# A change to a kernel

A Trainium2 kernel in Tile for eight cores. Each change is traced through the code before it is run; then its result is given, and at the end why.

## The inputs

From the reference program:

~~~python
kernel_name = 'mk_seq_preln_d1_jaxref_r8_f33dcc'
~~~

The reference program's inputs, by name, type and shape, before any split over the cores:

~~~text
L0_attn_X: bfloat16 [1, 2048, 256]
L0_attn_ln_g: bfloat16 [256]
L0_attn_ln_b: bfloat16 [256]
L0_attn_Wq: bfloat16 [256, 256]
L0_attn_bq: bfloat16 [256]
L0_attn_Wk: bfloat16 [256, 256]
L0_attn_bk: bfloat16 [256]
L0_attn_Wv: bfloat16 [256, 256]
L0_attn_bv: bfloat16 [256]
L0_attn_Wo: bfloat16 [256, 256]
L0_attn_bo: bfloat16 [256]
L0_ffn_SU_ug: bfloat16 [256]
L0_ffn_SU_dp: bfloat16 [1024]
L0_ffn_Wscale_ug: bfloat16 [2048]
L0_ffn_Wscale_dp: bfloat16 [256]
L0_ffn_W_up: bfloat16 [1024, 256]
L0_ffn_W_gate: bfloat16 [1024, 256]
L0_ffn_W_down: bfloat16 [256, 1024]
~~~

## The kernel

This version passes the check below.

~~~python
import itertools
import numpy as np
import ml_dtypes
import concourse.bass as bass
from concourse import mybir
dt = mybir.dt
AF = mybir.ActivationFunctionType
ALU = mybir.AluOpType
AX = mybir.AxisListType
BF, F32, I32 = dt.bfloat16, dt.float32, dt.int32
G = [list(range(8))]
NEG = -1.0e9
EPS = 1e-5
MARGIN = 280.0
KEYS = 64
PACE = 40
LMAX = 1e30
def _had(n):
    h = np.array([[1.0]], np.float32)
    while h.shape[0] < n:
        h = np.block([[h, h], [h, -h]])
    return h
def _blk(a):
    return a.reshape(2, 128, 256).transpose(1, 0, 2).reshape(128, 512)
_CW = {}
NC0 = 128 * 3 + 2
def _consts():
    p = np.arange(128)
    tri = np.where(p[:, None] > p[None, :], NEG, 0.0)
    hm = np.zeros((128, 2), np.float32)
    for h in range(2):
        for o in (0, 64):
            hm[o + 16 * h:o + 16 * h + 16, h] = 1.0
            hm[o + 32 + h, h] = 1.0
    half = np.concatenate([np.eye(128)[:, 64 * (r % 2):64 * (r % 2) + 64] for r in range(8)], 1)
    parts = [
        ("ident", np.eye(128)),
        ("tri", tri),
        ("maskq", np.concatenate([tri.T[:, 0:64]] * 2, 1)),
        ("hm", hm),
        ("maskf", tri.T),
        ("H", _blk(_had(256) / 16.0)),
        ("Hp", _had(128)),
        ("Hn", -_had(128)),
        ("half", half),
    ]
    off = 0
    for n, a in parts:
        _CW[n] = (off, off + a.shape[1])
        off += a.shape[1]
    return np.concatenate([a for _, a in parts], 1).astype(np.float32).astype(ml_dtypes.bfloat16)
def input_shard_spec():
    ax = ("core_a", "core_b", "hbm")
    return {
        "L0_attn_Wq": (None, ax),
        "L0_attn_Wk": (None, ax),
        "L0_attn_Wv": (None, ax),
        "L0_attn_bq": (ax,),
        "L0_attn_bk": (ax,),
        "L0_attn_bv": (ax,),
        "L0_ffn_W_up": (ax, None),
        "L0_ffn_W_gate": (ax, None),
        "L0_ffn_W_down": (ax, None),
        "L0_ffn_Wscale_dp": (ax,),
    }
def kernel(tc, ins, outs):
    nc = tc.nc
    V, A, T, P, SY = nc.vector, nc.scalar, nc.tensor, nc.gpsimd, nc.sync
    I = {k.split("_", 1)[1]: v for k, v in ins.items()}
    out = outs[0]
    cdram = nc.inline_tensor(_consts(), name="consts")
    ncw = cdram.shape[1] - 512
    eng = mybir.EngineType
    with (
        tc.tile_pool(name="sb", bufs=1) as sb,
        tc.tile_pool(name="wk", bufs=2) as wk,
        tc.tile_pool(name="pp", bufs=5) as pp,
        tc.tile_pool(name="psS", bufs=2, space=bass.MemoryType.PSUM) as psS,
        tc.tile_pool(name="psA", bufs=1, space=bass.MemoryType.PSUM) as psA,
        tc.tile_pool(name="psM", bufs=3, space=bass.MemoryType.PSUM) as psM,
    ):
        def m(shape, d, name):
            return psM.tile(shape, d, name=name, tag="m")
        def cc(n, a=None, b=None):
            o, e = _CW[n]
            return cst[:, o + (a or 0): (e if b is None else o + b)]
        def gather(*pairs):
            with tc.collective(replica_groups=G, shared_outs=[d for d, _ in pairs], sems=len(pairs)) as cl:
                incs = [cl.remote_dma_broadcast_einops(d, a, remote_sem=r, repeat="R p f -> S p R f")
                        for r, (d, a) in zip(cl.sems, pairs)]
                for r, inc, (d, _) in zip(cl.sems, incs, pairs):
                    cl.wait_inc(r, inc, acquire=[d])
        xs = sb.tile([128, 2, 256], BF, name="xs")
        xr = I["attn_X"][0].rearrange("(c r j) d -> r c j d", c=4, r=8)
        cst = sb.tile([128, ncw], BF, name="cst")
        gb = sb.tile([128, 2, 2], BF, name="gb")
        wraw = sb.tile([128, 3, 2, 32], BF, name="wraw")
        braw = sb.tile([1, 3, 32], BF, name="braw")
        with tc.manual_schedule(engines={eng.SP, eng.Activation}):
            pid = SY.partition_id()
            for t in range(2):
                SY.dma_start(xs[:, t, :], xr[bass.ds(pid, 1), 2 * t:2 * t + 2].rearrange("r c j d -> (r c) j d"))
            A.dma_start(cst[:, 0:NC0], cdram[:, 0:NC0])
            A.dma_start(gb[:, 0, :], I["attn_ln_g"].rearrange("(k p) -> p k", p=128))
            A.dma_start(gb[:, 1, :], I["attn_ln_b"].rearrange("(k p) -> p k", p=128))
            for i, n in ((1, "k"), (0, "q")):
                A.dma_start(wraw[:, i], I[f"attn_W{n}"].rearrange("(k p) c -> p k c", p=128))
            wsu = sb.tile([128, 2, 1], BF, name="wsu")
            wn = sb.tile([128, 2, 256], BF, name="wn")
            wsd = sb.tile([32, 1], BF, name="wsd")
            wd = sb.tile([32, 1024], BF, name="wd")
            su = sb.tile([128, 2], BF, name="su")
            sd = sb.tile([128, 8], BF, name="sd")
            x4 = sb.tile([64, 2, 256], BF, name="x4")
            bob = sb.tile([128, 256], BF, name="bob")
            wo = sb.tile([128, 2, 256], BF, name="wo")
            wqk = sb.tile([128, 2, 128], BF, name="wqk")
            brow = sb.tile([1, 128], BF, name="brow")
            hs = sb.tile([128, 64], BF, name="hs")
            SY.dma_start(wsu[:], I["ffn_Wscale_ug"].rearrange("(g r p) -> p g r", g=2, r=8)[:, :, bass.ds(pid, 1)])
            SY.dma_start(wn[:, 0, :], I["ffn_W_up"][:, :])
            SY.dma_start(wn[:, 1, :], I["ffn_W_gate"][:, :])
            SY.dma_start(wsd[:], I["ffn_Wscale_dp"].rearrange("(p o) -> p o", o=1))
            SY.dma_start(wd[:], I["ffn_W_down"][:, :])
            for i, n in ((1, "k"), (0, "q"), (2, "v")):
                SY.dma_start(braw[:, i, :], I[f"attn_b{n}"].rearrange("(o c) -> o c", o=1))
            SY.dma_start(cst[:, NC0:ncw], cdram[:, NC0:ncw])
            SY.dma_start(wraw[:, 2], I["attn_Wv"].rearrange("(k p) c -> p k c", p=128))
            SY.dma_start(su[:], I["ffn_SU_ug"].rearrange("(k p) -> p k", p=128))
            SY.dma_start(sd[:], I["ffn_SU_dp"].rearrange("(k p) -> p k", p=128))
            SY.dma_start(bob[:], I["attn_bo"].rearrange("(o d) -> o d", o=1).to_broadcast([128, 256]))
            SY.dma_start(x4[:].unsqueeze(1), xr[bass.ds(pid, 1), 2:4].rearrange("r c j d -> j r c d"))
            SY.dma_start(hs[:].unsqueeze(1), cdram[:, ncw:ncw + 512].rearrange("p (r n) -> p r n", r=8)[:, bass.ds(pid, 1), :])
            SY.dma_start(wo[:], I["attn_Wo"].rearrange("(k p) d -> p k d", p=128))
        warm = sb.tile([128, 512], BF, name="warm")
        onesr = sb.tile([1, 128], BF, name="onesr")
        onec = sb.tile([128, 1], BF, name="onec")
        gbf = sb.tile([128, 2, 2], F32, name="gbf")
        bcol = sb.tile([128, 3], F32, name="bcol")
        hmf = sb.tile([128, 2], F32, name="hmf")
        bvb = sb.tile([128, 32], F32, name="bvb")
        nb = sb.tile([128, 2, 256], BF, name="nb")
        xnT = sb.tile([128, 2, 2, 2, 64], BF, name="xnT")
        xa = [sb.tile([128, 8, 2, 64], BF, name=f"xa{c}") for c in range(2)]
        xa23 = sb.tile([128, 8, 2, 2, 64], BF, name="xa23")
        mhalf = sb.tile([128, 1], F32, name="mhalf")
        qT = [sb.tile([128, 512], BF, name=f"qT{c}") for c in range(4)]
        kT = [sb.tile([128, 2, 512], BF, name=f"kT{c}") for c in range(4)]
        va = [sb.tile([128, 4, 2, 32], BF, name=f"va{c}") for c in range(4)]
        cm = [sb.tile([128, 4, 128], BF, name=f"cm{c}") for c in range(4)]
        kz = sb.tile([128, 2, KEYS], BF, name="kz")
        xb01 = sb.tile([128, 256], F32, name="xb01")
        xb = sb.tile([64, 2, 256], F32, name="xb")
        flg = sb.tile([128, 4, 8], F32, name="flg")
        ans = [sb.tile([128, 8, 32], BF, name=f"an{c}") for c in range(4)]
        rcv = [sb.tile([128, 8, 32], BF, name=f"rcv{c}") for c in range(4)]
        fl = sb.tile([128, 2], BF, name="fl")
        flall = sb.tile([128, 8, 2], BF, name="flall")
        wall = sb.tile([128, 8, 768], BF, name="wall")
        oall = {c: sb.tile([128 if c == 0 else 64, 8, 256], BF, name=f"oall{c}") for c in (0, 2)}
        oal = sb.tile([64, 8, 2, 128], BF, name="oal")
        def tok(c, k):
            return xa[c][:, :, k, :] if c < 2 else xa23[:, :, c - 2, k, :]
        def clear(c):
            P.memset(va[c][:], 0.0)
            P.memset(va[c][:, :, :, 16:17], 1.0)
            P.memset(cm[c][:], 0.0)
        mvs = [sb.tile([128, 2], F32, name=f"mv{t}") for t in range(2)]
        rss = [sb.tile([128, 1], F32, name=f"rs{t}") for t in range(2)]
        def stats(t):
            st = wk.tile([128, 6], F32, name="st")
            V.bn_stats(st[:], xs[:, t, :])
            V.bn_aggr(mvs[t][:], st[:])
            ve = wk.tile([128, 1], F32, name="ve")
            V.tensor_scalar(ve[:], mvs[t][:, 1:2], 1.0 + EPS, EPS * EPS, ALU.mult, ALU.add)
            P.tensor_tensor(rss[t][:], ve[:], mhalf[:], ALU.pow)
        def normed(t):
            V.tensor_scalar(nb[:, t, :], xs[:, t, :], mvs[t][:, 0:1], rss[t][:], ALU.subtract, ALU.mult)
            if t == 0:
                V.tensor_copy(gbf[:], gb[:])
            else:
                biases()
            pt = m([128, 2, 2, 64], BF, "pt")
            for k in range(2):
                T.transpose(pt[:, k].rearrange("p c n -> p (c n)"), nb[:, t, 128 * k:128 * k + 128], cc("ident"))
            return pt
        def own(t, pt):
            for k in range(2):
                V.tensor_scalar(xnT[:, t, :, k, :], pt[:, k], gbf[:, 0, k:k + 1], gbf[:, 1, k:k + 1], ALU.mult, ALU.add)
            if t == 0:
                with tc.collective(replica_groups=G, shared_outs=[xa[0][:], xa[1][:]], sems=2) as cl:
                    for c in range(2):
                        inc = cl.remote_dma_broadcast_einops(
                            xa[c][:].rearrange("p R k n -> p R (k n)"), xnT[:, 0, c].rearrange("p k n -> p (k n)"),
                            remote_sem=cl.sems[c], repeat="R p f -> S p R f")
                    for c in range(2):
                        cl.wait_inc(cl.sems[c], inc, acquire=[xa[c][:]])
            else:
                gather((xa23[:].rearrange("p R c k n -> p R (c k n)"), xnT[:, 1].rearrange("p c k n -> p (c k n)")))
        def biases():
            pb_ = m([128, 33], F32, "pbias")
            T.matmul(pb_[:, 0:1], lhsT=brow[:], rhs=onesr[:, 0:1], start=True, stop=True)
            T.matmul(pb_[:, 1:33], lhsT=onesr[:], rhs=braw[:, 2, :], start=True, stop=True)
            V.tensor_copy(bcol[:, 0:1], pb_[:, 0:1])
            V.tensor_scalar(bcol[:, 1:3], hmf[:], pb_[:, 0:1], None, ALU.mult)
            V.tensor_copy(bvb[:], pb_[:, 1:33])
        def proj(c):
            p = m([128, 512], F32, "pj")
            for k in range(2):
                T.matmul(p[:], lhsT=wqk[:, k, :], rhs=tok(c, k), start=k == 0, stop=k == 1)
            return p
        def evac_k(c, p):
            masked(kT[c][0:64], p[64:128], 512)
        def masked(dst, src, n):
            V.scalar_tensor_tensor(dst, src.unsqueeze(1).to_broadcast([64, 2, n]), bcol[64:128, 0:1],
                                   hmf[64:128].unsqueeze(2).to_broadcast([64, 2, n]), ALU.add, ALU.mult)
        def evac_q(c, p):
            V.tensor_scalar(qT[c][:], p[:], bcol[:, 0:1], None, ALU.add)
        def proj_max(c):
            mx = wk.tile([128, 4, 2], F32, name="mx")
            pm = m([128, 4, 2, KEYS], F32, "pm")
            for j in range(4):
                T.matmul(pm[:, j], lhsT=qT[c][:, 128 * j:128 * j + 128], rhs=kz[:], start=True, stop=True)
            V.tensor_reduce(mx[:], pm[:], axis=AX.X, op=ALU.max)
            set_shift(c, mx)
        def set_shift(c, mx):
            V.tensor_scalar(cm[c][:, :, 32:34], mx[:], -1.0, -MARGIN, ALU.mult, ALU.add)
        def first_chunk(pt1):
            half = [slice(0, 256), slice(256, 512)]
            p = [m([128, 256], F32, f"p0{e}") for e in range(2)]
            for e in range(2):
                for k in range(2):
                    T.matmul(p[e][:], lhsT=wqk[:, k, :], rhs=xa[0][:, 4 * e:4 * e + 4, k, :], start=k == 0, stop=k == 1)
            masked(kz[0:64], p[0][64:128, 0:KEYS], KEYS)
            V.tensor_scalar(qT[0][:, half[0]], p[0][:], bcol[:, 0:1], None, ALU.add)
            A.activation(qT[0][:, half[1]], p[1][:], AF.Identity, bias=bcol[:, 0:1])
            own(1, pt1)
            clear(1)
            ph1 = prep_hup()
            A.copy(suf[:], su[:])
            for h in range(2):
                evac_k0(p, 0, h)
            pm = [psS.tile([128, 256], F32, name=f"pm0{e}", tag="S") for e in range(2)]
            mx = [wk.tile([128, 2, 2], F32, name=f"mx0{e}") for e in range(2)]
            for j in range(4):
                o = pm[j // 2][:, 128 * (j % 2):128 * (j % 2) + 128]
                T.matmul(o, lhsT=qT[0][:, 128 * j:128 * j + 128], rhs=kz[:].rearrange("p h n -> p (h n)"), start=True, stop=j > 0)
                if j == 0:
                    T.matmul(o, lhsT=cc("ident"), rhs=cc("maskq"), start=False, stop=True)
            p1 = proj(1)
            for e in range(2):
                V.tensor_reduce(mx[e][:], pm[e][:].rearrange("p (j h n) -> p j h n", j=2, h=2), axis=AX.X, op=ALU.max)
                V.tensor_scalar(cm[0][:, 2 * e:2 * e + 2, 32:34], mx[e][:], -1.0, -MARGIN, ALU.mult, ALU.add)
            evac_k0(p, 1, 0)
            A.activation(qT[1][:], p1[:], AF.Identity, bias=bcol[:, 0:1])
            evac_k0(p, 1, 1)
            for e in range(2):
                ps = psS.tile([128, 256], F32, name=f"ps0{e}", tag="S")
                for j in range(2):
                    T.matmul(ps[:, 128 * j:128 * j + 128], lhsT=cm[0][:, 2 * e + j, :], rhs=cc("ident"), start=True, stop=True)
                V.tensor_copy(qT[0][32:64, half[e]], ps[32:64])
            return p1, ph1
        def evac_k0(p, e, h):
            A.activation(kT[0][0:64, h, 256 * e:256 * e + 256], p[e][64:128], AF.Identity,
                         bias=bcol[64:128, 1 + h:2 + h], scale=hmf[64:128, h:h + 1])
        def proj_shift(c):
            ps = m([128, 4, 128], F32, "ps")
            for j in range(4):
                T.matmul(ps[:, j, :], lhsT=cm[c][:, j, :], rhs=cc("ident"), start=True, stop=True)
            pf = ps[32:64].rearrange("p j n -> p (j n)")
            V.tensor_copy(qT[c][32:64], pf)
            shifted.add(c)
        def project(c):
            for k in range(2):
                yield 262, 0
                if k == 0:
                    p = m([128, 512], F32, "pj")
                T.matmul(p[:], lhsT=wqk[:, k, :], rhs=tok(c, k), start=k == 0, stop=k == 1)
            evac_q(c, p)
            yield from values(c)
            yield 270, 1
            proj_max(c)
            yield 270, 2
            proj_shift(c)
            yield 0, 1
            evac_k(c, p)
            keyed.add(c)
        def values(c):
            for j in range(4):
                if j % 2 == 0:
                    yield 210, 0
                if j == 0:
                    pv = m([128, 4, 32], F32, "pv")
                for e in range(2):
                    po = pv[64 * e:64 * e + 64, j, :]
                    for k in range(2):
                        T.matmul(po, lhsT=tok(c, k)[:, 2 * j + e, :],
                                 rhs=wraw[:, 2, k, :], start=k == 0, stop=k == 1)
            V.tensor_tensor(va[c][:, :, :, 0:16], pv[:].rearrange("p j (h r) -> p j h r", h=2),
                            bvb[:].rearrange("p (h r) -> p h r", h=2).unsqueeze(1).to_broadcast([128, 4, 2, 16]), ALU.add)
        accs, Ss, prs, done = {}, {}, {}, {}
        shifted, keyed = {0}, {0, 1}
        def span(c, kb):
            return max(0, 128 * (kb - 4 * c))
        def parts(c, kb):
            if kb == 4 * c + 2:
                return [(kb, 256, 256), (kb + 1, 384, 128)]
            return [(kb, span(c, kb), span(c, kb))]
        def first(c, kb):
            return min(p[2] for p in parts(c, kb))
        def scores(c, kb):
            assert c in shifted
            S = Ss[c, kb] = psS.tile([128, 2, 512], F32, name="S", tag="S")
            for b, q0, o in parts(c, kb):
                kc, kj = b // 4, b % 4
                assert kc in keyed
                if c == 0 and kb == 0:
                    for e in (0, 256):
                        for h in range(2):
                            T.matmul(S[:, h, e:e + 256], lhsT=kT[0][:, h, 0:128], rhs=qT[0][:, e:e + 256], start=True, stop=True)
                    continue
                for h in range(2):
                    T.matmul(S[:, h, o:o + 512 - q0], lhsT=kT[kc][:, h, 128 * kj:128 * kj + 128], rhs=qT[c][:, q0:512],
                             start=True, stop=kb != 14)
                    if kb == 14:
                        T.matmul(S[:, h, o:o + 128], lhsT=cc("ident"), rhs=cc("tri"), start=False, stop=True)
        def exps(c, kb):
            o = first(c, kb)
            pr = prs[c, kb] = pp.tile([128, 2, 512], BF, name="pr")
            A.activation(pr[:, :, o:512], Ss.pop((c, kb))[:, :, o:512], AF.Exp, scale=0.25)
            if 4 * c <= kb < 14:
                n = len(parts(c, kb))
                v = pr[:, :, o:o + 128 * n].rearrange("p h (b i) -> p h b i", b=n)
                P.affine_select(out=v, in_=v, pattern=[[0, 2], [0, n], [1, 128]],
                                compare_op=ALU.is_ge, fill=zero, base=0, channel_multiplier=-1)
        def av(c, kb):
            if kb == 0:
                accs[c] = psA.tile([128, 4, 2, 17], F32, name="acc", tag="acc")
                T.matmul(accs[c][:].rearrange("p j h r -> p (j h r)"), lhsT=warm[:, 0:128], rhs=warm[:, 0:136], start=True, stop=True)
            pr = prs.pop((c, kb))
            for b, q0, o in parts(c, kb):
                for j in range(q0 // 128, 4):
                    for h in range(2):
                        T.matmul(accs[c][:, j, h, :], lhsT=pr[:, h, o - q0 + 128 * j:o - q0 + 128 * j + 128], rhs=va[b // 4][:, b % 4, h, 0:17],
                                 start=False, stop=True, skip_group_check=True)
            done[c] = done.get(c, 0) + 1
            if done[c] == 4 * c + 3:
                rl = wk.tile([128, 4, 2], F32, name="rl")
                V.reciprocal(rl[:], accs[c][:, :, :, 16])
                for e in range(2):
                    V.tensor_tensor(ans[c][:].rearrange("p (j e) (h r) -> p j e h r", e=2, h=2)[:, :, e], accs[c][:, :, :, 0:16],
                                    rl[:].unsqueeze(3).to_broadcast([128, 4, 2, 16]), ALU.mult)
                V.tensor_scalar(flg[:, c].rearrange("p (s h) -> p s h", h=2), accs[c][:, :, :, 16], LMAX, None, ALU.is_le)
                send(c)
        def send(c):
            with tc.collective(replica_groups=G, shared_outs=[rcv[c][:]], sems=1) as cl:
                (r,) = cl.sems
                inc = cl.remote_dma_broadcast_einops(rcv[c][:], ans[c][:], remote_sem=r, rearrange="R p S f -> S p R f")
                cl.wait_inc(r, inc, acquire=[rcv[c][:]])
        def own_flags():
            V.tensor_reduce(fl[:, 0:1], flg[:].rearrange("p c s -> p (c s)"), axis=AX.X, op=ALU.min)
            V.tensor_copy(fl[:, 1:2], fl[:, 0:1])
        wsuf = sb.tile([128, 2, 1], F32, name="wsuf")
        suf = sb.tile([128, 2], F32, name="suf")
        wdf = sb.tile([32, 1], F32, name="wdf")
        wsc = sb.tile([128, 2, 256], BF, name="wsc")
        wds = sb.tile([32, 1024], BF, name="wds")
        wT = sb.tile([128, 2, 256], BF, name="wT")
        wdt = sb.tile([128, 8, 32], BF, name="wdt")
        mine = sb.tile([128, 768], BF, name="mine")
        def prep_scale():
            A.copy(wsuf[:], wsu[:])
            for g in range(2):
                A.activation(wsc[:, g, :], wn[:, g, :], AF.Copy, scale=wsuf[:, g, :])
            A.mul(wdf[:], wsd[:], 1.0 / 32)
            A.activation(wds[:], wd[:], AF.Copy, scale=wdf[:])
        def prep_up():
            pw = m([128, 2, 2, 128], BF, "pw")
            for k in range(2):
                for g in range(2):
                    T.transpose(pw[:, k, g, :], wsc[:, g, 128 * k:128 * k + 128], cc("ident"))
            V.tensor_copy(wT[:], pw[:].rearrange("p k g n -> p k (g n)"))
        def prep_down():
            pd = m([128, 8, 32], BF, "pd")
            for j in range(8):
                T.transpose(pd[:, j, :], wds[:, 128 * j:128 * j + 128], cc("ident")[0:32, 0:32])
            V.tensor_copy(wdt[:], pd[:])
        def prep_hup():
            ph1 = psA.tile([128, 2, 256], F32, name="ph1", tag="acc")
            for k in range(2):
                for j in range(2):
                    T.matmul(ph1[:, k, :], lhsT=cc("H", 256 * j + 128 * k, 256 * j + 128 * k + 128), rhs=wT[:, j, :],
                             start=j == 0, stop=j == 1)
            return ph1
        def evac_hup(ph1):
            for k in range(2):
                V.tensor_scalar(mine[:, 256 * k:256 * k + 256], ph1[:, k, :], suf[:, k:k + 1], None, ALU.mult)
        def hdown():
            for lo in range(0, 8, 2):
                yield 300, 0
                if lo == 0:
                    ph = m([128, 8, 32], F32, "ph")
                prep_hdown(ph, lo, lo + 2)
        def prep_hdown(ph, lo, hi):
            h8 = _had(8)
            for i in range(lo, hi):
                for j in range(8):
                    T.matmul(ph[:, i, :], lhsT=cc("Hp" if h8[i, j] > 0 else "Hn"), rhs=wdt[:, j, :],
                             start=j == 0, stop=j == 7)
            if hi == 8:
                V.tensor_tensor(mine[:, 512:768].rearrange("p (i o) -> p i o", i=8), ph[:],
                                sd[:].unsqueeze(2).to_broadcast([128, 8, 32]), ALU.mult)
        def gate_up(dst, c0, lo, hi, u):
            for i in range(lo, hi):
                for k in range(2):
                    T.matmul(dst[:, i - lo, :], lhsT=wall[:, i, 256 * k + c0:256 * k + c0 + 128], rhs=u[:, k, :],
                             start=k == 0, stop=k == 1)
        def down(po, zs, lo, hi):
            for i in range(lo, hi):
                T.matmul(po[:], lhsT=zs[:, i - lo, :], rhs=wall[:, :, 512 + 32 * i:544 + 32 * i], start=i == 0, stop=i == 7)
        DOWN, OUT, SEND = (261, 1), (0, 2), (0, 3)
        def tail(cs, last, with_flags=False):
            nt, c = 64 * len(cs), cs[0]
            hot = heat if last else (lambda n: None)
            res = xb01[:] if c == 0 else xb[:, c - 2, :]
            yield 70 * len(cs), 0
            if last:
                px = m([nt, 256], F32, "px")
                for i, r in enumerate((x4[:, c - 2, :], bob[0:nt, :])):
                    T.matmul(px[:], lhsT=cc("ident")[0:nt, 0:nt], rhs=r, start=i == 0, stop=False)
            pa = m([128, 2, nt], F32, "pa")
            for k in range(2):
                for e, ce in enumerate(cs):
                    T.matmul(pa[:, k, 64 * e:64 * e + 64], lhsT=rcv[ce][:, 4 * k:4 * k + 4, :].rearrange("p r f -> p (r f)"),
                             rhs=hs[:], start=True, stop=True)
            aT = wk.tile([128, 2, nt], BF, name="aT")
            V.tensor_copy(aT[:], pa[:])
            yield 262, 2 - int(last)
            if not last:
                px = m([nt, 256], F32, "px")
            for k in range(2):
                T.matmul(px[:], lhsT=aT[:, k, :], rhs=wo[:, k, :], start=k == 0 and not last, stop=k == 1)
            x2 = wk.tile([nt, 256], F32, name="x2")
            st = wk.tile([nt, 6], F32, name="st2")
            if last:
                V.bn_stats(st[:], px[:])
            else:
                V.tensor_tensor(x2[:], px[:], res, ALU.add)
                V.bn_stats(st[:], x2[:])
            mv = wk.tile([nt, 2], F32, name="mv2")
            V.bn_aggr(mv[:], st[:])
            rs = wk.tile([nt, 1], F32, name="rs2")
            ve = wk.tile([nt, 1], F32, name="ve2")
            V.tensor_scalar(ve[:], mv[:, 1:2], EPS, None, ALU.add)
            yield 0, 2
            P.tensor_tensor(rs[:], ve[:], mhalf[0:nt, :], ALU.pow)
            yield 0, 1
            n = wk.tile([nt, 256], BF, name="n")
            if last:
                V.tensor_scalar(n[:], px[:], mv[:, 0:1], None, ALU.subtract)
                dg = wk.tile([nt, nt], BF, name="dg")
                V.tensor_scalar(dg[:], cc("ident")[0:nt, 0:nt], rs[:], None, ALU.mult)
            else:
                V.tensor_scalar(n[:], x2[:], mv[:, 0:1], rs[:], ALU.subtract, ALU.mult)
            yield 70 * len(cs), 1
            hot(3)
            pn = m([128, 2, nt], F32 if last else BF, "pn")
            for k in range(2):
                if last:
                    T.matmul(pn[:, k, :], lhsT=n[:, 128 * k:128 * k + 128], rhs=dg[:], start=True, stop=True)
                else:
                    T.transpose(pn[:, k, :], n[:, 128 * k:128 * k + 128], cc("ident")[0:nt, 0:nt])
            u = wk.tile([128, 2, nt], BF, name="u")
            V.tensor_copy(u[:], pn[:])
            if last:
                V.tensor_copy(x2[:], px[:])
                pgs = [psS.tile([128, 4, 64], F32, name=f"pgl{f}", tag="S") for f in range(2)]
                pus = [m([128, 4, 64], F32, f"pul{f}") for f in range(2)]
                sil = [wk.tile([128, 4, 64], BF, name=f"sil{f}") for f in range(2)]
                z = [wk.tile([128, 4, 64], BF, name=f"zl{f}") for f in range(2)]
                yield 0, 0
                for f in range(2):
                    gate_up(pgs[f], 128, 4 * f, 4 * f + 4, u)
                    A.activation(sil[f][:], pgs[f][:], AF.Silu)
                for f in range(2):
                    gate_up(pus[f], 0, 4 * f, 4 * f + 4, u)
                yield 0, 0
                for f in range(2):
                    V.tensor_tensor(z[f][:], sil[f][:], pus[f][:], ALU.mult)
                osl = [wk.tile([64, 128], BF, name=f"osl{f}") for f in range(2)]
                pol = [psS.tile([64, 128], F32, name=f"pol{f}", tag="S") for f in range(2)]
                for f in range(2):
                    for i in range(8):
                        T.matmul(pol[f][:], lhsT=z[i // 4][:, i % 4, :], rhs=wall[:, 4 * f:4 * f + 4, 512 + 32 * i:544 + 32 * i],
                                 start=i == 0, stop=i == 7)
                    V.tensor_tensor(osl[f][:], pol[f][:], x2[:, 128 * f:128 * f + 128], ALU.add)
                with tc.collective(replica_groups=G, shared_outs=[oal[:]], sems=2) as cl:
                    for f in range(2):
                        inc = cl.remote_dma_broadcast_einops(oal[:, :, f, :], osl[f][:], remote_sem=cl.sems[f], repeat="R p f -> S p R f")
                    for f in range(2):
                        cl.wait_inc(cl.sems[f], inc, acquire=[oal[:, :, f, :]])
                return
            z = wk.tile([128, 8, nt], BF, name="z")
            R = len(cs)
            w = 8 // R
            for r in range(R):
                i0 = w * r
                yield 270, 1 - r
                pg = m([128, w, nt], F32, "pg")
                gate_up(pg[:, 0:w // 2], 128, i0, i0 + w // 2, u)
                yield 270, 0
                gate_up(pg[:, w // 2:w], 128, i0 + w // 2, i0 + w, u)
                yield 270, 1
                th = wk.tile([128, w, nt], F32, name="th")
                A.activation(th[:], pg[:], AF.Tanh, scale=0.5)
                pup = m([128, w, nt], F32, "pup")
                gate_up(pup[:, 0:w // 2], 0, i0, i0 + w // 2, u)
                yield 270, 0
                z1 = wk.tile([128, w, nt], F32, name="z1")
                V.scalar_tensor_tensor(z1[:], th[:], 1.0, pg[:], ALU.add, ALU.mult)
                gate_up(pup[:, w // 2:w], 0, i0 + w // 2, i0 + w, u)
                yield 0, 1
                V.scalar_tensor_tensor(z[:, i0:i0 + w, :], z1[:], 0.5, pup[:], ALU.mult, ALU.mult)
            for i in range(0, 8, 2):
                yield DOWN if i == 0 else (262, 0)
                if i == 0:
                    po = m([nt, 256], F32, "po")
                down(po, z[:, i:i + 2], i, i + 2)
            yield OUT
            os_ = wk.tile([nt, 256], BF, name="os")
            V.tensor_tensor(os_[:], po[:], x2[:], ALU.add)
            yield SEND
            if c == 3:
                gather((oal[:].rearrange("p r f d -> p r (f d)"), os_[:]))
                return
            gather((oall[c][:], os_[:]), *([(flall[:], fl[:])] if with_flags else []))
            for e, ce in enumerate(cs):
                SY.dma_start(out[0, 512 * ce:512 * ce + 512].rearrange("(r j) d -> j r d", r=8), oall[c][64 * e:64 * e + 64])
        def fallback():
            for c in range(4):
                evac_q(c, proj(c))
                part = wk.tile([128, 4, 2, 4], F32, name="part")
                V.memset(part[:], NEG)
                for j in range(4):
                    for b in range(c + 1):
                        w = 512 if b < c else 128 * (j + 1)
                        for h in range(2):
                            pm = m([128, 512], F32, "pmf")
                            T.matmul(pm[:, 0:w], lhsT=qT[c][:, 128 * j:128 * j + 128], rhs=kT[b][:, h, 0:w],
                                     start=True, stop=b < c)
                            if b == c:
                                T.matmul(pm[:, w - 128:w], lhsT=cc("ident"), rhs=cc("maskf"), start=False, stop=True)
                            V.tensor_reduce(part[:, j, h, b:b + 1], pm[:, 0:w], axis=AX.X, op=ALU.max)
                mx = wk.tile([128, 4, 2], F32, name="mx")
                V.tensor_reduce(mx[:], part[:], axis=AX.X, op=ALU.max)
                set_shift(c, mx)
                proj_shift(c)
            for c in range(4):
                done[c] = 0
                for kb in range(4 * c + 3):
                    scores(c, kb)
                    exps(c, kb)
                    av(c, kb)
                if c:
                    run(tail([0, 1] if c == 1 else [c], False))
        def run(*gs):
            for _ in itertools.chain(*gs):
                pass
        def heat(n):
            w = psA.tile([128, 512], F32, name="heat", tag="acc")
            for _ in range(n):
                T.matmul(w[:], lhsT=warm[:, 0:128], rhs=warm[:], start=True, stop=True)
        zero = P.to_reg(0.0)
        with tc.manual_schedule(engines={eng.PE, eng.Activation, eng.DVE, eng.Pool}):
            V.memset(warm[:], 0.0)
            V.memset(wqk[:], 0.0)
            V.memset(brow[:], 0.0)
            V.memset(brow[:, 96:98], 1.0)
            V.memset(kz[:], 0.0)
            for c in range(2):
                V.memset(kT[c][64:128], 0.0)
            P.memset(mhalf[:], -0.5)
            P.memset(onesr[:], 1.0)
            P.memset(onec[:], 1.0)
            clear(0)
            for c in range(2, 4):
                P.memset(kT[c][64:128], 0.0)
            heat(12)
            stats(0)
            for i in (1, 0):
                A.copy(wqk[:, :, 64 * i:64 * i + 32], wraw[:, i])
            prep_scale()
            own(0, normed(0))
            heat(2)
            V.tensor_copy(hmf[:], cc("hm"))
            stats(1)
            prep_up()
            heat(4)
            for i in (1, 0):
                V.tensor_copy(brow[:, 64 * i:64 * i + 32], braw[:, i, :])
            pt1 = normed(1)
            p1, ph1 = first_chunk(pt1)
            proj_max(1)
            scores(0, 0)
            evac_hup(ph1)
            run(values(0))
            clear(2)
            clear(3)
            P.tensor_tensor(xb01[:], xs[:, 0, :], bob[:], ALU.add)
            P.tensor_tensor(xb[:], x4[:], bob[0:64].unsqueeze(1).to_broadcast([64, 2, 256]), ALU.add)
            steps = [(c, kb) for c in range(4) for kb in range(4 * c + 3)]
            def unit(f, cost, *a):
                yield cost, 0
                f(*a)
            chains = [
                [0, 0, unit(proj_shift, 270, 1)],
                [0, 0, unit(evac_k, 0, 1, p1)],
                [1, 5, project(2)],
                [4, 6, values(1)],
                [5, 9, unit(prep_down, 300)],
                [7, 13, hdown()],
                [13, 13, unit(gather, 0, (wall[:], mine[:]))],
                [11, 16, project(3)],
                [25, 40, tail([2], False)],
                [14, 40, tail([0, 1], False, True)],
            ]
            nxt = {id(g): next(g[2]) for g in chains}
            late, lag = [], (3, 2)
            room = 0
            for n, (c, kb) in enumerate(steps):
                if n + 1 < len(steps):
                    scores(*steps[n + 1])
                exps(c, kb)
                room = min(room, 100) + 1.66 * (512 - first(c, kb)) + 52 + PACE
                if n + 1 < len(steps):
                    room -= sum(1.03 * (512 - q0) for _, q0, _ in parts(*steps[n + 1]))
                for q in [q for q in late if n - q >= (lag[steps[q][1]] if steps[q][1] < 2 else 1 + (steps[q][1] >= 4 * steps[q][0]))]:
                    av(*steps[q])
                    room -= sum(0.36 * (512 - q0) for _, q0, _ in parts(*steps[q]))
                    late.remove(q)
                late.append(n)
                for g in chains:
                    while nxt[id(g)] is not None and n >= g[0]:
                        cost, gap = nxt[id(g)]
                        if gap:
                            g[0] = max(g[0], n + gap) if g[0] <= n else g[0]
                            nxt[id(g)] = (cost, 0)
                            continue
                        if cost and room < cost / 2 and n < g[1]:
                            break
                        room -= cost
                        nxt[id(g)] = next(g[2], None)
            for q in late:
                av(*steps[q])
            own_flags()
            def finish(g, *stop):
                while nxt[id(g)] is not None and nxt[id(g)] not in stop:
                    nxt[id(g)] = next(g[2], None)
            for g in chains[:-2] + chains[-1:]:
                finish(g, SEND)
            finish(chains[-2], DOWN, OUT, SEND)
            t3 = tail([3], True)
            next(t3)
            next(t3)
            run(chains[-1][2])
            next(t3)
            finish(chains[-2], OUT, SEND)
            next(t3)
            next(t3)
            finish(chains[-2])
            f1 = wk.tile([128, 1], BF, name="f1")
            V.tensor_reduce(f1[:], flall[:, :, 0], axis=AX.X, op=ALU.min)
            next(t3)
            pfl = psA.tile([1, 1], F32, name="pfl", tag="acc")
            T.matmul(pfl[:], lhsT=f1[:], rhs=onec[:], start=True, stop=True)
            fi = wk.tile([1, 1], I32, name="fi")
            V.tensor_scalar(fi[:], pfl[:], 127.5, None, ALU.is_lt)
            next(t3)
            run(t3)
        bad = nc.values_load(fi[0:1, 0:1], min_val=0, max_val=1)
        with tc.If(bad > 0):
            fallback()
        SY.dma_start(out[0, 1536:2048].rearrange("(r j) d -> j r d", r=8), oal[:].rearrange("p r f d -> p r (f d)"))
~~~

## The check

Each version is built for the chip and then run in the instruction-level simulator with its race detector on. The run must end, and the outputs must be finite and agree with the reference within bounds. A version can fail by a data race, a semaphore race, a deadlock, NaN or inf, wrong values, a read of memory that it has not written, or a refusal by the build. The simulator fills memory that was never written with NaN and refuses most reads of bytes that still belong to an earlier tile. Tile gives a tile its slot at its first write; tiles of one tag take their slots in the order in which the code first writes them, while other ready work may be reordered; a deadlock over slots is found when the kernel is built.

## Change 1, to the kernel above

~~~diff
--- before.py
+++ after.py
@@ -13,7 +13,7 @@
 EPS = 1e-5
 MARGIN = 280.0
 KEYS = 64
-PACE = 40
+PACE = 200
 LMAX = 1e30
 def _had(n):
     h = np.array([[1.0]], np.float32)
@@ -418,8 +418,9 @@
         def down(po, zs, lo, hi):
             for i in range(lo, hi):
                 T.matmul(po[:], lhsT=zs[:, i - lo, :], rhs=wall[:, :, 512 + 32 * i:544 + 32 * i], start=i == 0, stop=i == 7)
+        flag_state = []
         DOWN, OUT, SEND = (261, 1), (0, 2), (0, 3)
-        def tail(cs, last, with_flags=False):
+        def tail(cs, last):
             nt, c = 64 * len(cs), cs[0]
             hot = heat if last else (lambda n: None)
             res = xb01[:] if c == 0 else xb[:, c - 2, :]
@@ -530,10 +531,13 @@
             os_ = wk.tile([nt, 256], BF, name="os")
             V.tensor_tensor(os_[:], po[:], x2[:], ALU.add)
             yield SEND
+            flags = [(flall[:], fl[:])] if flag_state == ["own"] else []
+            if flags:
+                flag_state[0] = "sent"
             if c == 3:
                 gather((oal[:].rearrange("p r f d -> p r (f d)"), os_[:]))
                 return
-            gather((oall[c][:], os_[:]), *([(flall[:], fl[:])] if with_flags else []))
+            gather((oall[c][:], os_[:]), *flags)
             for e, ce in enumerate(cs):
                 SY.dma_start(out[0, 512 * ce:512 * ce + 512].rearrange("(r j) d -> j r d", r=8), oall[c][64 * e:64 * e + 64])
         def fallback():
@@ -622,7 +626,7 @@
                 [13, 13, unit(gather, 0, (wall[:], mine[:]))],
                 [11, 16, project(3)],
                 [25, 40, tail([2], False)],
-                [14, 40, tail([0, 1], False, True)],
+                [14, 40, tail([0, 1], False)],
             ]
             nxt = {id(g): next(g[2]) for g in chains}
             late, lag = [], (3, 2)
@@ -653,6 +657,7 @@
             for q in late:
                 av(*steps[q])
             own_flags()
+            flag_state.append("own")
             def finish(g, *stop):
                 while nxt[id(g)] is not None and nxt[id(g)] not in stop:
                     nxt[id(g)] = next(g[2], None)
@@ -663,6 +668,9 @@
             next(t3)
             next(t3)
             run(chains[-1][2])
+            if flag_state == ["own"]:
+                gather((flall[:], fl[:]))
+                flag_state[0] = "sent"
             next(t3)
             finish(chains[-2], OUT, SEND)
             next(t3)
~~~

### Trace

1. The diff, hunk by hunk.
 - `PACE = 200` replaces 40. It changes only the Python number `room`, and so the trips in which chain pieces are emitted. Tags reached: "m" (psM, 3 bufs) and the wk tags.
 - `flag_state = []` is a Python list; `tail` loses `with_flags`.
 - At SEND, `tail` adds the pair `(flall, fl)` only when `flag_state == ["own"]`, then marks it "sent".
 - The chain call becomes `tail([0, 1], False)`.
 - After `own_flags()`, "own" is appended.
 - After `run(chains[-1][2])`, a separate `gather((flall[:], fl[:]))` runs if the state is still "own".

2. What does PACE not move? `steps` gives c=0 at n 0–2, c=1 at 3–9, c=2 at 10–20, c=3 at 21–35. `scores`, `exps` and `av` go by n and `lag` alone. q=9 runs at n=11 and calls `send(1)`; q=20 runs at n=22 and calls `send(2)`. The tails start at 14 and 25, after those sends. Tags S, acc and pr therefore keep their order inside the loop.

3. First trips, with `room`. A full step adds 849.92+252, less 527.36 for the next scores and 184.32 per full av.
 - n=0: 1101.92−395.52=706.4. `proj_shift(1)` leaves 436.4; `evac_k(1)` runs, freeing p1.
 - n=1: 989.44−395.52=593.9. Both 262 pieces of `project(2)` run, leaving 69.9; its "pj" is live.
 - n=2: 219.5, first half of its values, "pv" live. n=3: 261.5, second half, pv read by the add.
 - n=4: 487.8, `proj_max(2)`, then the first half of `values(1)`. n=5: values(1) ends, then `prep_down`.
 - n=6: 94 is under 135, but n<5 is false, so `proj_shift(2)` is forced. n=7: `evac_k(2)` frees pj; hdown takes "ph".
 At most two m tiles stay live across a yield (pj with pv), plus a brief one. pj stays live while several later m tiles come and go, so a free slot is needed rather than strict rotation. The page on Tile says slots come from a free pool.

4. Middle trips.
 - hdown: lo=0 at n=7, lo=2 and 4 at n=8, lo=6 at n=10. So `mine` is complete before `gather(wall, mine)` at n=13. `prep_down` at n=5 wrote `wdt` first.
 - project(3): both matmuls at 11, values at 12, `proj_max` at 14 (at 13 the room of 121.6 is under 135), `proj_shift` at 16, `evac_k` at 17.
 - tail [0,1]: pa at 14, px at 16, rs at 18, n at 19, pn at 21 (at 20 the room of 65.3 is under 70), first pg at 22, pup at 23, z half at 24.
 Do the asserts hold? `scores(2,0)` is emitted at n=9 and 2 is shifted at 6. `scores(2,8)` comes at 17 and 2 is keyed at 7. `scores(3,0)` comes at 20, shifted at 16. `scores(3,12)` comes at 32, keyed at 17. `va[1]` is written at 5 and read at 9 by q=7; `va[2]` and `va[3]` are ready at 3 and 12. All hold.

5. Do the two tails now crowd the three "m" slots?
 - n=25: tail 2 uses pa briefly; tail 01 opens its second pg. n=27: tail 2 uses px briefly (copied into x2); tail 01 reads pg and opens pup. During px only pg is held.
 - z1 reads pg, freeing it; then z reads pup, freeing it.
 - n=30: po of tail 01 opens, i=0 and 2. n=31: pn of tail 2, brief, with po held; down i=4.
 - n=32: 490.2, both gate halves into pg of tail 2, room −49.8. Held: po, pg.
 - n=33: 1052.2−395.5−184.3=472.3. pup of tail 2 opens, leaving 202.3. Held: po, pg, pup, exactly three, and nothing else asks.
 - z1 frees pg; OUT of tail 01 has gap 2.
 - n=35: z of tail 2 frees pup; DOWN's gap sets its nxt to (261, 0). The loop ends with po of tail 01 held.
 The fourth tile never precedes the release it needs, so no slot cycle is found.

6. The end of the loop. Tail 01 is at OUT with nxt (0, 0), so SEND was not reached inside the loop. `own_flags()` writes `fl`, "own" is appended, and `finish(g, SEND)` emits `os_` and stops at (0, 3); po is freed.
 Tail 2 holds (261, 0), which is not equal to DOWN (261, 1). Does `finish(chains[-2], DOWN, OUT, SEND)` run past its stop? It does: all four down pieces run and it stops at OUT with its po held. Then t3 takes px (held) and pa (brief): three at most. `finish(chains[-2])` reads po before t3 writes pn; `V.tensor_copy(x2[:], px[:])` frees px, and u's copy frees pn, before pul0 and pul1 are first written. That fits.

7. Are the flags sent exactly once, and after they are written? `run(chains[-1][2])` resumes after SEND with state "own", so the gather carries `(flall, fl)` with `sems=len(pairs)`=2, and the state becomes "sent". The extra gather is skipped. Tail 2's SEND sees "sent" and sends only `oall[2]`. `f1` reads `flall` after that gather, whose `wait_inc` acquires it. Had tail 01 sent early, the state would be [] and the separate gather, or tail 2's, would still write `flall` before `f1`. In `fallback` the state is "sent", so its tails send no flags, as `with_flags=False` did. Every core emits the same program, so the sends match.

8. The wk tags, two bufs. "x2": tail 01's is last read by `os_` before t3's first write; tail 2's is the other slot. "z": z01 is read through n=34 while z2 takes the other slot at 35; t3 uses zl0 and zl1. "u": u01's last read is at n=28, u2 is written at 31, u3 comes later. "th" and "z1" are read within a trip or two. "aT", "n", "st2", "mv2", "rs2" and "ve2" are each consumed before a third is written. No crossing.

9. PSUM and accumulation. The Trainium skill's PSUM page says a first_mm matmul clears bits over a whole bank. po and pj are accumulated across yields while other tiles start groups. Can those groups clear their bits? A PSUM tile is padded to a bank, so another tile's start lands in another bank. Inside pg, pup and ph each group finishes before the next starts. Arithmetic is unchanged.

10. Weighing. The riskiest new place is n=33, where three m tiles are held; it closes because the z1 read of pg comes before any fourth write. The flag transfer closes through `flag_state == ["own"]` and the gather's `acquire`. No fault was found; the forecast is a pass.

Verdict before the run: it passes the check (chance of passing: 91 in 100).

### Result

The version passed the check.

## Why change 1 passed

A near version read memory that it had not written, or went out of bounds:

~~~text
concourse.bass_interp.WorkerFailure: Worker process crashed during simulation: 1 (exit code 1), 2 (exit code 1), 3 (exit code 1), 4 (exit code 1), 5 (exit code 1), 6 (exit code 1), 8 (exit code 1)
Worker 1 raised RuntimeError: Attempt to read data for sbuf tensor fl_198 (id: 64) accessed memory that's uninitialized
(The other workers' errors are in this exception's `raised`, and on stderr.)
~~~

From that version to this one:

~~~diff
--- before.py
+++ after.py
@@ -419,6 +419,7 @@
             for i in range(lo, hi):
                 T.matmul(po[:], lhsT=zs[:, i - lo, :], rhs=wall[:, :, 512 + 32 * i:544 + 32 * i], start=i == 0, stop=i == 7)
+        flag_state = []
         DOWN, OUT, SEND = (261, 1), (0, 2), (0, 3)
-        def tail(cs, last, with_flags=False):
+        def tail(cs, last):
             nt, c = 64 * len(cs), cs[0]
             hot = heat if last else (lambda n: None)
@@ -531,8 +532,11 @@
             V.tensor_tensor(os_[:], po[:], x2[:], ALU.add)
             yield SEND
+            flags = [(flall[:], fl[:])] if flag_state == ["own"] else []
+            if flags:
+                flag_state[0] = "sent"
             if c == 3:
                 gather((oal[:].rearrange("p r f d -> p r (f d)"), os_[:]))
                 return
-            gather((oall[c][:], os_[:]), *([(flall[:], fl[:])] if with_flags else []))
+            gather((oall[c][:], os_[:]), *flags)
             for e, ce in enumerate(cs):
                 SY.dma_start(out[0, 512 * ce:512 * ce + 512].rearrange("(r j) d -> j r d", r=8), oall[c][64 * e:64 * e + 64])
@@ -623,5 +627,5 @@
                 [11, 16, project(3)],
                 [25, 40, tail([2], False)],
-                [14, 40, tail([0, 1], False, True)],
+                [14, 40, tail([0, 1], False)],
             ]
             nxt = {id(g): next(g[2]) for g in chains}
@@ -654,4 +658,5 @@
                 av(*steps[q])
             own_flags()
+            flag_state.append("own")
             def finish(g, *stop):
                 while nxt[id(g)] is not None and nxt[id(g)] not in stop:
@@ -664,4 +669,7 @@
             next(t3)
             run(chains[-1][2])
+            if flag_state == ["own"]:
+                gather((flall[:], fl[:]))
+                flag_state[0] = "sent"
             next(t3)
             finish(chains[-2], OUT, SEND)
~~~

The riskiest point is when tail `[0, 1]` reaches `SEND`. With `PACE = 200`, a recount from the printed loop puts its last `down` piece at n=30, `os_` at n=32 and its send at n=35, the last trip. `own_flags()`, the only writer of `fl`, comes after the loop.

In the near version that chain was `tail([0, 1], False, True)`, so its gather at n=35 took `(flall[:], fl[:])` and read an `fl` that nothing had written. This matches the message "sbuf tensor fl_198 (id: 64) accessed memory that's uninitialized". The deciding rule is the check's, repeated by the message: a read of never-written bytes by a `repeat=` send of its SBUF source is refused.

In this version, `flags = [(flall[:], fl[:])] if flag_state == ["own"] else []` yields no pair at n=35, because `flag_state` is still empty. Then `own_flags()` writes `fl` and `flag_state.append("own")` records it. Tail 01 is exhausted, so `run(chains[-1][2])` emits nothing, and `if flag_state == ["own"]:` emits the separate gather. Its `wait_inc` with `acquire=[d]` makes the later read of `flall` into `f1` wait for the count. The state becomes "sent", so tail 2 sends no second copy, and every core emits the same program.

On a chip. No chip run of this version is shown, and a pass in the simulator leaves that open.

The trace in hindsight. The forecast was right, by the wrong path. Only step 7's conditional "Had tail 01 sent early" describes how the flags travel in this run.

False steps:
- 3: "n=2: 219.5, first half": room is 432.0 and both halves run. So `proj_max(2)` is at n=3, all of `values(1)` at n=4, `proj_shift(2)` at n=5 (room 584.88, so it is not "forced" at 6) and `evac_k(2)` at n=6.
- 4: "65.3" at n=20 is 277.76, so pn comes then; hdown's lo=2 is at n=7, and its lo=6 is at n=8, not "n=10". Tail 01's first pg, pup and z half follow at 21, 22 and 23, not 22, 23 and 24. The order that the asserts need still holds with 2 shifted at 5 and keyed at 6, `va[1]` written at 4 and `va[2]` at 2.
- 5: tail 01's second pg opens at n=23 and its pup at n=25, so pup, not pg, is held beside px at n=27; po opens at n=28, not "n=30"; n=33 holds two m tiles (pg, pup), not "exactly three"; tail 2's z is written at n=34, and the loop ends with tail 2's po held, not "po of tail 01".
- 6: "SEND was not reached inside the loop": it was, at n=35; tail 2 holds (262, 0), not "(261, 0)", so three of its down pieces ran at n=35 and `finish` runs only the last, not "all four".
- 7: "The extra gather is skipped": it runs.
- 8: z01 is last read at n=30, not "n=34", and z2 is written at n=34, not 35; u01 is last read at n=26, not "n=28".
- 10: "three m tiles" at n=33 repeats step 5.

The pass settles the slot doubt.

To carry over. When a pacing constant moves generator pieces between loop trips, recount the trip of each send and check that the source it reads was written earlier in the emitted order. Where a state flag guards it, follow the early-send path as well as the late one.
